# A change to a kernel

A Trainium2 kernel in raw Bass. Each change is traced through the code before it is run; then its result is given, and at the end why.

## The inputs

From the reference program:

~~~python
kernel_name = 'mk_cond_resid_d2_seqx_r4_fb6a28'
~~~

The reference program's inputs, by name, type and shape:

~~~text
x: float32 [4, 512, 256]
cond_1024: float32 [4, 256]
L0_cond_w_q: float32 [256, 256]
L0_cond_b_q: float32 [256]
L0_cond_w_k: float32 [256, 256]
L0_cond_b_k: float32 [256]
L0_cond_w_v: float32 [256, 256]
L0_cond_b_v: float32 [256]
L0_cond_w_o: float32 [256, 256]
L0_cond_b_o: float32 [256]
L0_cond_w_f1: float32 [256, 1024]
L0_cond_b_f1: float32 [1024]
L0_cond_w_f2: float32 [1024, 256]
L0_cond_b_f2: float32 [256]
L0_cond_w_ada: float32 [256, 1536]
L0_cond_b_ada: float32 [1536]
L1_cond_Wx: float32 [256, 1024]
L1_cond_Wh: float32 [256, 1024]
L1_cond_b: float32 [1024]
~~~

## The kernel

This version passes the check below. Parts that the changes do not touch are left out, as marked.

~~~python
import math
from contextlib import ExitStack
import numpy as np
import concourse.bass as bass
from concourse import mybir
F32 = mybir.dt.float32
F16 = mybir.dt.float16
I32 = mybir.dt.int32
ALU = mybir.AluOpType
ACT = mybir.ActivationFunctionType
AX = mybir.AxisListType
B, T, D, H, FF, P = 4, 512, 256, 16, 1024, 128
HD = D // H
KD = D // P
KF = FF // P
NB = T // P
NT = B * NB
HP = H // 2
GC = 4 * D // P
EPS, LN_EPS = 1e-7, 1e-6
MAX_TANH = float(np.float32(1.0 - 1e-5))
REACH = float(np.arctanh(np.float64(MAX_TANH)))
def _beta(a, b):
    return math.exp(math.lgamma(a) + math.lgamma(b) - math.lgamma(a + b))
HEAD = _beta(HD / 2, 0.5) / _beta(D / 2, 0.5)
TINY = 1e-30
QK_UP = 256.0
V_UP = 4096.0
H_UP = 2.0 ** 14
SERIES_BELOW = 0.01
class Chain:
    def __init__(self, eng, sem, held, per_round):
        self.eng, self.sem, self.held, self.per_round, self.base, self.n = eng, sem, held, per_round, 0, 0
    def round(self, number):
        self.base, self.n = (number - 1) * self.per_round, 0
    def link(self, ins):
        self.n += 1
        ins.then_inc(self.sem, 1)
        self.eng.wait_ge(self.sem, self.base + self.n)
        self.eng.sem_inc(self.held, 1)
    def send(self, ins):
        self.n += 1
        ins.then_inc(self.sem, 1)
    def full(self):
        assert self.n == self.per_round, (self.n, self.per_round)
NUMBERS = 800
FIRST = -150
PAUSE = 65
ROW_TILE = 64
SETTLE = 13
HEADS = B * NB * H
BATCHED = 2 * B * H
MERGED_AHEAD = 6
BEFORE_STEPS = -82
CONVERT_AT = (7, 12, 13, 15, 16, 17, 18, 23, 24, 25, 26, 27, 28, 29, 30, 31)
RING = 32
# ... lines 57 to 63 stand in the diff
    block = n // (B * H)
    i = n % (B * H)
    return (FIRST + i, BEFORE_STEPS + i, 46 + 2 * i, 174 + 2 * i)[block]
def merged_slot(k):
# ... lines 68 to 73 stand in the diff
    [(merged_slot(k) + SETTLE, 0, ("merged", k)) for k in range(NT)] +
    [(RING * n - PAUSE + 1, 2, ("rows", n)) for n in range(NT)] +
# ... lines 76 to 81 stand in the diff
    attention(g)
    for k in range(NT):
        if 0 <= g - merged_slot(k) <= SETTLE:
            merged(k, g - merged_slot(k))
    newest = (g + PAUSE) // RING
    for n in (newest - 1, newest):
        if 0 <= n < NT and g + PAUSE - RING * n < ROW_TILE:
            post(n, g + PAUSE - RING * n)
    if g > RING and g % RING == 4:
        out(g // RING - 1)
def bass_hyperbolic_block_then_lstm(nc, x, cond, w_q, b_q, w_k, b_k, w_v, b_v, w_o, b_o, w_f1, b_f1, w_f2, b_f2,
                                    w_ada, b_ada, w_x, w_h, b_l, out):
    ctx = ExitStack()
    with ctx:
        def sb(name, shape, dt=F32):
            return ctx.enter_context(nc.sbuf_tensor(name, shape, dt))
        def sem(name):
            return ctx.enter_context(nc.semaphore(name))
        wo = sb("wo", [P, KD, D])
        wf1 = sb("wf1", [P, KD, FF])
        wf2 = sb("wf2", [P, KF, D])
        wx = sb("wx", [P, KD, 4 * D])
        wh16 = sb("wh16", [P, 2, KD, 4 * D], F16)
        bo = sb("bo", [P, D])
        bf1c = sb("bf1c", [P, KF])
        bf2 = sb("bf2", [P, D])
        blc = sb("blc", [P, GC])
        blc2 = sb("blc2", [P, GC])
        badac = sb("badac", [P, 6 * KD])
        ident = sb("ident", [P, P])
        ident16 = sb("ident16", [P, P], F16)
        ones = sb("ones", [P, P])
        adac = sb("adac", [P, 2 * KD, B])
        rows = sb("rows", [P, 4, D])
        cst = sb("cst", [P, 3, NT])
        big1 = sb("big1", [P, 8])
        sc = sb("sc", [P, NUMBERS])
        unit = sb("unit", [P, GC])
        h0c = sb("h0c", [P, GC, B])
        kap = sb("kap", [P, NT])
        kmn = sb("kmn", [P, NT])
        mv6 = sb("mv6", [P, 3, 6])
        mv = sb("mv", [P, NT, 2])
        mv1 = sb("mv1", [P, 2])
        nfrow = sb("nfrow", [1, P])
        c0T = sb("c0T", [P, KD, B])
# ... lines 128 to 132 left out
        oT = sb("oT", [P, 2, KD, NB, B, RING])
        xr = sb("xr", [P, 3, D])
        X = sb("X", [P, 3, D])
        hs = sb("hs", [P, 2, KD, B, RING])
        w32 = sb("w32", [P, 8, T])
        weights = w32[:, 4:8, :].rearrange("p m t -> p (m t)").bitcast(F16).rearrange("p (m w t) -> p m w t", m=4, w=2)
        zeros = sb("zeros", [P, D], F16)
# ... lines 140 to 145 left out
        xw = arena[:, 0:2 * RING * GC * B].rearrange("p (g b t) -> p g b t", g=GC, b=B)
        fT = arena[:, 2048:3072].rearrange("p (c t) -> p c t", c=KF)
        fsq = arena[:, 3072:4096].rearrange("p (c t) -> p c t", c=KF)
# ... lines 149 to 155 left out
        XT = XTf.rearrange("p (k t) -> p k t", k=KD)
# ... lines 157 to 180 left out
        psum = ctx.enter_context(nc.psum_tensor("psum", [P, 8, 512], F32))
        bank = [psum[:, i, :] for i in range(8)]
        pF, pO, pA = bank[5], bank[6], bank[7]
        pV, pM, pP = bank[2], bank[3], bank[4]
# ... lines 185 to 189 left out
        def hold(eng, name, value):
            eng.wait_ge(s[name], value)
# ... lines 192 to 203 left out
        def clip(ch, dst, nsq, w, a, b, done=None):
# ... lines 205 to 207 left out
            last = g.tensor_scalar(dst, b, REACH, 1.0, ALU.mult, ALU.min)
            if done is None:
                ch.link(last)
            else:
                last.then_inc(done, 1)
        def row_ratio(ch, n):
            g = nc.gpsimd
            m, var, nsq = mv1[:, 0:1], mv1[:, 1:2], one(f"x2q{n % 2}")
            ch.link(g.tensor_scalar(one("tb"), m, m, var, ALU.mult, ALU.add))
            ch.link(g.tensor_scalar(nsq, one("tb"), float(D), None, ALU.mult))
            power(ch, one("ta"), nsq, HALF_UP, 1)
            ch.send(g.tensor_scalar(one("nd1"), one("ta"), EPS, None, ALU.max))
            ch.link(g.tensor_scalar(one("nc1"), one("ta"), EPS, MAX_TANH, ALU.max, ALU.min))
            ch.link(g.tensor_scalar(one("tb"), one("nc1"), -1.0, 1.0, ALU.mult, ALU.add))
            power(ch, one("tc"), one("tb"), DOWN, 1)
            g.tensor_scalar(one("z1"), one("nc1"), 1.0, one("tc"), ALU.add, ALU.mult).then_inc(s["n_z"], 1)
        def row_series(ch):
            g = nc.gpsimd
            ch.send(g.tensor_scalar(one("z2"), one("z1"), 2.0, None, ALU.mult))
            ch.send(g.tensor_tensor(one("ndi"), one("nd1"), cst[:, DOWN, 0:1], ALU.pow))
            ch.send(g.tensor_scalar(one("negm"), mv1[:, 0:1], -1.0, None, ALU.mult))
            ch.send(g.tensor_copy(one("varn"), mv1[:, 1:2]))
            ch.link(g.tensor_tensor(one("nn"), one("nc1"), one("nc1"), ALU.mult))
            ch.send(g.tensor_scalar(one("small"), one("nn"), SERIES_BELOW, None, ALU.is_lt))
            ch.link(g.tensor_scalar(one("ser"), one("nn"), 1.0 / 9, 1.0 / 7, ALU.mult, ALU.add))
            for term in (1.0 / 5, 1.0 / 3, 1.0):
                ch.link(g.tensor_scalar(one("ser"), one("ser"), one("nn"), term, ALU.mult, ALU.add))
        def row_scale(ch, done):
            g = nc.gpsimd
            ch.send(g.tensor_scalar(one("la"), one("lE"), -2.0, one("z2"), ALU.mult, ALU.add))
            ch.link(g.tensor_tensor(one("lb"), one("z1"), one("lE"), ALU.add))
            power(ch, one("lc"), one("lb"), DOWN, 1)
            ch.link(g.tensor_scalar(one("L1"), one("la"), one("lc"), one("ly"), ALU.mult, ALU.add))
            ch.link(g.tensor_scalar(one("lam"), one("L1"), one("ndi"), 0.5, ALU.mult, ALU.mult))
            ch.link(g.tensor_tensor(one("ta"), one("ser"), one("lam"), ALU.subtract))
            ch.link(g.tensor_scalar(one("lamf"), one("ta"), one("small"), one("lam"), ALU.mult, ALU.add))
            ch.link(g.tensor_tensor(one("tb"), one("lamf"), one("lamf"), ALU.mult))
            ch.link(g.tensor_scalar(one("tc"), one("tb"), one("varn"), LN_EPS, ALU.mult, ALU.add))
            power(ch, one("ta"), one("tc"), HALF_DOWN, 1)
            g.tensor_tensor(one("kapn"), one("lamf"), one("ta"), ALU.mult).then_inc(done, 1)
        CHUNK = (0, 1, 6, 7, 2, 3, 4, 5)
        UNIT = (0.5,) * 2 + (1.0,) * 2 + (0.5,) * 4
        GROUP_ROWS = (bank[6][:, 0:D], bank[6][:, D:2 * D])
        GATE_BANKS = ((pA, 0, 4), (pF, 4, 2), (pO, 6, 2))
        def gate_cols(which, r):
# ... lines 253 to 258 stand in the diff
        W1 = 2 * HD + 1
        def x_of(n):
            return xr[:, n % 3, :]
        def X_of(n):
            return X[:, n % 3, :]
        block = ctx.enter_context(nc.Block())
        @block.sync
        def _(sp):
            sp.dma_start(c0, cond).then_inc(s["ld_c"], 16)
            for j in range(NB):
                sp.dma_start(xin[:, B * j:B * (j + 1), :], x[:, j * P:(j + 1) * P, :].rearrange("b p d -> p b d")).then_inc(s[f"ld_x{j}"], 16)
            for i, w in enumerate((w_q, w_k, w_v)):
                sp.dma_start(wqkv[:, :, i, :], w.rearrange("(k p) n -> p k n", p=P)).then_inc(s["ld_q"], 16)
            sp.dma_start(wo[:], w_o.rearrange("(k p) n -> p k n", p=P)).then_inc(s["ld_w"], 16)
            sp.dma_start(wf1[:], w_f1.rearrange("(k p) n -> p k n", p=P)).then_inc(s["ld_w"], 16)
            sp.dma_start(wf2[:], w_f2.rearrange("(k p) n -> p k n", p=P)).then_inc(s["ld_w"], 16)
            sp.dma_start(wx[:], w_x.rearrange("(k p) n -> p k n", p=P)).then_inc(s["ld_w"], 16)
            sp.dma_start(bf1c[:], b_f1.rearrange("(c p) -> p c", p=P), allow_slow_non_contiguous=True).then_inc(s["ld_w"], 16)
            sp.dma_start(blc[:], b_l.rearrange("(c p) -> p c", p=P), allow_slow_non_contiguous=True).then_inc(s["ld_w"], 16)
            def load_rows(n):
                for b in range(B):
                    sp.dma_start(xr[RING * b:RING * (b + 1), n % 3, :], x[b, RING * n:RING * (n + 1), :]).then_inc(s[f"ld_r{n % 3}"], 16)
            for n in range(3):
                load_rows(n)
            for n in range(NT):
                if n + 3 < NT:
                    sp.wait_ge(s["n_X"], n + 1)
                    load_rows(n + 3)
                sp.wait_ge(s["o_s"], n + 1)
                for b in range(B):
                    sp.dma_start(out[b, RING * n:RING * (n + 1), :], ot[n % 2][RING * b:RING * (b + 1), :]).then_inc(s[f"o_d{n % 2}"], 16)
            for i in range(2):
                sp.wait_ge(s[f"o_d{i}"], 16 * B * NT // 2)
        @block.gpsimd
        def _(pool):
            g = nc.gpsimd
            g.memset(ones[:], 1.0).then_inc(s["pchain"], 1)
            hold(pool, "pchain", 1)
            g.affine_select(out=ident[:], in_=ones[:], compare_op=ALU.is_equal, fill=0.0, base=0,
                            pattern=[[-1, P]], channel_multiplier=1).then_inc(s["pchain"], 1)
            hold(pool, "pchain", 2)
            g.tensor_copy(ident16[:], ident[:]).then_inc(s["consts"], 1)
            for i, e in enumerate((-0.5, 0.5, -1.0)):
                g.memset(cst[:, i, :], e).then_inc(s["pchain"], 1)
            hold(pool, "pchain", 5)
            for i, ((lo, hi), which) in enumerate((tiles, which) for tiles in (FIRST_TILES, LAST_TILES) for which in (HALF_UP, HALF_DOWN)):
# ... lines 305 to 355 left out
            def mobius_arg(ch, p, done):
# ... lines 357 to 362 left out
                g.tensor_scalar(N("ar"), N("cd"), N("n2i"), N("s1"), ALU.mult, ALU.mult).then_inc(s[done], 1)
            def mobius_factors(ch, p, nsq_x, done):
# ... lines 365 to 373 left out
                g.tensor_tensor(N("al"), N("cu"), N("den"), ALU.mult).then_inc(s[done], 1)
                g.tensor_scalar(N("be"), N("fac"), N("nb"), N("den"), ALU.mult, ALU.mult).then_inc(s[done], 1)
# ... lines 376 to 387 left out
            def post(n, r):
# ... lines 389 to 421 left out
                if r == 50:
                    hold(pool, "n_xa2", n + 1)
                    hold(pool, "n_th2", n + 1)
                    mobius_factors(ch, "B", one(f"x2q{n % 2}"), "n_ab2")
# ... lines 426 to 428 left out
        def _(pe):
            mm, tr = nc.tensor.matmul, nc.tensor.transpose
# ... lines 431 to 436 left out
            for c in range(2 * KD):
                for kc in range(KD):
                    last = mm(bank[1][:, c * B:(c + 1) * B], wada[:, kc, c * P:(c + 1) * P], c0T[:, kc, :],
# ... lines 440 to 448 left out
            def row_norm(k):
# ... lines 450 to 452 left out
                for c in range(KD):
                    last = mm(bank[1][:, 0:1], usq[:, c, :], ones[:, 0:1], start=c == 0, stop=c == KD - 1)
                last.then_inc(s["p_n"], 1)
            def linears(k):
# ... lines 457 to 461 left out
                for i in range(3):
                    for kc in range(KD):
                        last = mm(bank[2 + i][:, 0:D], uT[:, k % 2, kc, :], wqkv[:, kc, i, :], start=kc == 0, stop=kc == KD - 1,
                                  skip_group_check=True)
                last.then_inc(s["p_mm"], 1)
            def heads_turned(k):
# ... lines 468 to 470 left out
                for hp in range(HP):
                    last = tr(half_words(5)[:, hp * P:(hp + 1) * P],
                              stack[:, 2 * hp:2 * hp + 2, :, :].rearrange("p h a e -> p (h a e)"), ident16[:])
# ... lines 474 to 477 left out
                for hp in range(HP):
                    last = tr(half_words(7)[:, hp * P:(hp + 1) * P],
                              qstack[:, 2 * hp:2 * hp + 2, :, :].rearrange("p h a e -> p (h a e)"), ident16[:])
                last.then_inc(s["p_qT"], 1)
            def between_turns(turn):
# ... lines 483 to 485 left out
                if turn == 1:
                    pe.wait_ge(s["pk"], 2)
                    mm(bank[6][:, 256:257], ones[0:1, :], big1[0:1, 4:5], start=True, stop=True, skip_group_check=True).then_inc(s["wmax"], 1)
                if turn in (3, 4, 6, 7):
                    i = (3, 4, 6, 7).index(turn)
# ... lines 491 to 495 left out
                    for kc in range(KD):
                        last = mm(GROUP_ROWS[i % 2], c0R[:, kc, :, :].rearrange("p b t -> p (b t)"), wada[:, kc, part * D:(part + 1) * D],
                                  start=kc == 0, stop=kc == KD - 1, skip_group_check=True)
                    last.then_inc(s["gp"], 1)
                if 9 <= turn < 13:
# ... lines 501 to 503 left out
                    for gi in (2 * (turn - 9), 2 * (turn - 9) + 1):
                        c = CHUNK[gi]
                        for kc in range(KD):
                            last = mm(bank[6][:, gi * B:(gi + 1) * B], wh[:, kc, c * P:(c + 1) * P], c0T[:, kc, :],
                                      start=kc == 0, stop=kc == KD - 1, skip_group_check=True)
# ... lines 509 to 521 left out
            for i in range(6):
                mm(pO[:, 0:D], ident16[:], zeros[:], start=True, stop=True, skip_group_check=True)
# ... lines 524 to 528 left out
            SCORE_BANKS = (bank[0], bank[1], pF, pO)
            def scores(m):
# ... lines 531 to 533 left out
                pe.wait_ge(s["t_e"], m - 1)
                for kc in range(NB):
                    last = mm(bank[m % 2][:, kc * P:(kc + 1) * P], kT[part, b, hp, kc * P:(kc + 1) * P],
                              qTs[part, k, hp, :], start=True, stop=True, skip_group_check=True)
                last.then_inc(s["t_S"], 1)
            def paired_scores(m):
                k, hp = m // H, m % H // 2
                if m >= 4:
                    pe.wait_ge(s["t_e"], m - 2)
                for kc in range(NB):
                    for half in range(2):
                        part = slice(64 * half, 64 * half + 64)
                        last = mm(SCORE_BANKS[m % 4 + half][:, kc * P:(kc + 1) * P], kT[part, k % B, hp, kc * P:(kc + 1) * P],
                                  qTs[part, k, hp, :], start=True, stop=True, skip_group_check=True)
                last.then_inc(s["t_S"], 2)
            def weighted(m):
                k, h = m // H, m % H
                pe.wait_ge(s["t_l"], 2 * (m - BATCHED) + 2)
                if m == BATCHED:
                    pe.wait_ge(s["c_lo"], NT)
                if m % 8 == 0:
                    pe.wait_ge(s["t_u"], 2 * B + (m - BATCHED) // 8)
                for kc in range(NB):
                    for wl in range(2):
                        last = mm(pV[:, h % 8 * W1:(h % 8 + 1) * W1], weights[:, m % 4, wl, kc * P:(kc + 1) * P], vs16[:, k % B, kc, h, :],
                                  start=kc == 0 and wl == 0, stop=kc == NB - 1 and wl == 1, skip_group_check=True)
                last.then_inc(s["t_AV"], 1)
            def four_weighted(first, half):
                k = first // H
                if half == 0:
                    pe.wait_ge(s["t_e"], first + 4)
                    if first % H == 0 and k >= 2:
                        pe.wait_ge(s["t_u"], k - 1)
                for kc in (2 * half, 2 * half + 1):
                    for m in range(first, first + 4):
                        h = m % H
                        last = mm(SUM_BANKS[k % 2][32 * (h % 4):32 * (h % 4) + HD + 1, h // 4 * P:(h // 4 + 1) * P], vs[:, k % B, kc, h, :],
                                  w32[:, m % 8, kc * P:(kc + 1) * P], start=kc == 0, stop=kc == NB - 1, skip_group_check=True)
# ... lines 572 to 575 left out
                for i in range(4):
                    last = tr(SUM_BANKS[k % 2][:, i * P:(i + 1) * P], oc[:, i * P:(i + 1) * P], ident[:])
                last.then_inc(s["t_T"], 1)
            def attention(t):
                for half in range(2):
                    m = HEAD_AT.get(t - 6 - 2 * half, HEADS)
                    if m < BATCHED and m % 4 == 0:
                        four_weighted(m, half)
                m = HEAD_AT.get(t - 7, HEADS)
                if m < BATCHED and m % H == H - 1:
                    turned_back(m // H)
                m = HEAD_AT.get(t, HEADS)
                if m < BATCHED and m % 2 == 1:
                    paired_scores(m - 1)
                if HEAD_AT.get(t - 5, 0) >= BATCHED:
                    weighted(HEAD_AT[t - 5])
                if BATCHED <= m < HEADS:
                    scores(m)
            def wait_pM(use, n):
                before = PM_ORDER.index((use, n)) - 1
                if before >= 0:
                    kind, i = PM_ORDER[before]
                    read, each = PM_READ[kind]
                    pe.wait_ge(s[read], each * (i + 1))
            def merged(k, r):
                if r == SETTLE:
                    pe.wait_ge(s["m_oS"], k + 1)
                    wait_pM("merged", k)
                    for c in range(KD):
                        last = tr(pM[:, c * P:(c + 1) * P], oS[:, c * P:(c + 1) * P], ident[:])
                    last.then_inc(s["m_oT"], 1)
            def post(n, r):
                if r in (1, 2):
                    kc = r - 1
                    if kc == 0:
                        pe.wait_ge(s["m_oc"], B * (n // B + 1))
                        wait_pM("rows", n)
                    last = mm(pM[:, 0:D], oT[:, n // B % 2, kc, n % B, :, :].rearrange("p b t -> p (b t)"), wo[:, kc, :], start=kc == 0, stop=kc == KD - 1,
                              skip_group_check=True)
                    if kc == KD - 1:
                        last.then_inc(s["n_wo"], 1)
                if r == 25:
                    pe.wait_ge(s["n_us"], n + 1)
                    if n >= 1:
                        pe.wait_ge(s["n_Xc"], n)
                        pe.wait_ge(s["n_a2"], n)
# ... lines 622 to 638 stand in the diff
                        if kc == KF - 1:
                            last.then_inc(s["n_f2"], 1)
                if 38 <= r < 42:
                    if r == 38:
                        wait_pM("norm", n)
                    pe.wait_ge(s["n_fsq"], 2 * n + 1 + (r - 38) // 2)
                    for c in (2 * (r - 38), 2 * (r - 38) + 1):
                        last = mm(pM[0:1, 0:P], ones[:, 0:1], fsq[:, c, :], start=c == 0, stop=c == KF - 1, skip_group_check=True)
                    if r == 41:
                        last.then_inc(s["n_nf"], 1)
                if r == 42:
                    pe.wait_ge(s["n_nfr"], n + 1)
                    mm(pM[:, D:D + 1], nfrow[0:1, :], ones[0:1, 0:1], start=True, stop=True, skip_group_check=True).then_inc(s["n_nft"], 1)
                if r == 56:
                    pe.wait_ge(s["n_X"], n + 1)
                    for c in range(KD):
                        last = tr(pP[:, c * P:(c + 1) * P], X_of(n)[:, c * P:(c + 1) * P], ident[:])
                    last.then_inc(s["n_XT"], 1)
                for gi in range(GC):
                    if r == GATES_AT[gi]:
# ... lines 659 to 669 stand in the diff
                n = i // RING
                pe.wait_ge(s["n_xc"], GC * n + GC)
                if i == 0:
                    pe.wait_ge(s["l_x0"], 1)
                    pe.wait_ge(s["w_lo"], GC)
                    pe.wait_ge(s["t_u"], 2 * B)
                at_ = i % (2 * RING)
                for (bk, g0, w), read in zip(GATE_BANKS, ("l_gA", "l_gF", "l_gO")):
                    if i > 0:
                        pe.wait_ge(s[read], i)
                    mm(bk[:, 0:ROUND * w * B * 2].rearrange("p (t c e) -> p c t e", t=ROUND, e=2)[:, :, :, 0], ident[:],
                       xw[:, g0:g0 + w, :, at_:at_ + ROUND].rearrange("p g b t -> p (g b) t"), start=True, stop=True, skip_group_check=True)
            def gate_products(which, r):
                bk, g0, w = GATE_BANKS[which]
                for c in range(w):
                    cols = gate_cols(which, r)[:, c * B:(c + 1) * B, :]
                    for kc in range(KD):
                        for half in range(2):
                            last = mm(cols, wh16[:, half, kc, (g0 + c) * P:(g0 + c + 1) * P], hl[:, :, kc, :, 2].rearrange("p e b -> p b e"),
                                      start=False, stop=c == w - 1 and kc == KD - 1 and half == 1, skip_group_check=True)
                return last
            def step(i):
                if i % ROUND == 0:
                    put_round(i)
                pe.wait_ge(s["l_lo"], i + 1)
                gate_products(0, i % ROUND).then_inc(s["l_A"], 1)
                gate_products(1, i % ROUND).then_inc(s["l_F"], 1)
                gate_products(2, i % ROUND).then_inc(s["l_O"], 1)
            def out_rows(n):
                pe.wait_ge(s["l_hs"], RING * (n + 1))
                wait_pM("out", n)
                for kc in range(KD):
                    last = tr(pM[:, kc * P:(kc + 1) * P], hs[:, n % 2, kc, :, :].rearrange("p b t -> p (b t)"), ident[:])
                last.then_inc(s["o_T"], 1)
            def beside(t):
                cols = 264 * (t - 5 in HEAD_AT) + 256 * (t in HEAD_AT) + 256 * (t % RING == 4 and t > RING) + 2048 * ((t + 1) % ROUND == 0)
                for k in range(NT):
# ... lines 707 to 716 stand in the diff
                while lacking > 0:
                    n = min(D, max(lacking, 32))
                    mm(pF[:, D:D + n], ident16[:], zeros[:, 0:n], start=False, stop=False, skip_group_check=True)
                    lacking -= n
            for t in range(FIRST, T):
# ... lines 722 to 727 stand in the diff
                    keep_busy(t)
            out_rows(NT - 1)
        @block.scalar
        def _(act):
            A = nc.scalar.activation
            act.dma_start(wada, w_ada.rearrange("(k p) n -> p k n", p=P)).then_inc(s["ld_c"], 16)
            act.dma_start(badac[:], b_ada.rearrange("(c p) -> p c", p=P), allow_slow_non_contiguous=True).then_inc(s["ld_c"], 16)
            for i, bias in enumerate((b_q, b_k, b_v)):
                act.dma_start(bqkv[:, i, :], bias.partition_broadcast(P)).then_inc(s["ld_bq"], 16)
            act.dma_start(wh, w_h.rearrange("(k p) n -> p k n", p=P)).then_inc(s["ld_h"], 16)
            act.dma_start(bo[:], b_o.partition_broadcast(P)).then_inc(s["ld_b"], 16)
            act.dma_start(bf2[:], b_f2.partition_broadcast(P)).then_inc(s["ld_b"], 16)
            for i, part in enumerate((2, 5, 4, 3)):
                act.dma_start(rows[:, i, :], b_ada[part * D:(part + 1) * D].partition_broadcast(P)).then_inc(s["ld_b"], 16)
            nc.scalar.preload_act_table_set("natural_log_exp_and_others")
            def logs(tiles, number):
                lo, hi = tiles
                act.wait_ge(s["ln1z"], number)
                A(num(f"kL{lo}", hi - lo), num(f"kz{lo}", hi - lo), ACT.Ln).then_inc(s["lnr"], 1)
            def normed(k):
                if k >= 1:
                    act.wait_ge(s["p_xT"], k)
                if k == 0 or k == B:
                    act.wait_ge(s["ln1"], 1 + k // B)
                A(xn[:], xin[:, k, :], ACT.Identity, scale=kap[:, k:k + 1], bias=kmn[:, k:k + 1]).then_inc(s["p_xn"], 1)
            def modulated(k):
                b = k % B
                act.wait_ge(s["p_xT"], k + 1)
                if k == 0:
                    act.wait_ge(s["ada_s"], 1)
                if k >= 2:
                    act.wait_ge(s["p_mm"], k - 1)
                for c in range(KD):
                    last = A(uT[:, k % 2, c, :], bank[0][:, c * P:(c + 1) * P], ACT.Identity, scale=adac[:, KD + c, b:b + 1], bias=adac[:, c, b:b + 1])
                last.then_inc(s["p_uT"], 1)
                act.wait_ge(s["p_uT"], k + 1)
                if k >= 1:
                    act.wait_ge(s["p_n"], k)
                A(usq[:, :, :], uT[:, k % 2, :, :], ACT.Square).then_inc(s["p_usq"], 1)
            def squares(k):
                act.wait_ge(s["p_lin"], k + 1)
                if k >= 1:
                    act.wait_ge(s["p_s1"], k)
                A(tmp[:, 0:3 * D], lin_of(k).rearrange("p a d -> p (a d)"), ACT.Square).then_inc(s["p_sq"], 1)
            def roots(k):
# ... lines 773 to 785 left out
            def high_half(gi):
                c = CHUNK[gi]
                if gi == 0:
                    act.wait_ge(s["unit_s"], 1)
                A(wh16[:, 0, :, gi * P:(gi + 1) * P], wh[:, :, c * P:(c + 1) * P], ACT.Copy,
                  scale=big1[:, 6:7] if UNIT[gi] == 1.0 else big1[:, 5:6]).then_inc(s["w_hi"], 1)
            logs(FIRST_TILES, 1)
            normed(0)
            for turn in range(-2, NT + 2):
# ... lines 795 to 808 left out
                if 4 <= turn < 4 + GC:
# ... lines 810 to 813 left out
            def attention(t):
                scale = 1.0 / (math.sqrt(HD) * QK_UP * QK_UP)
                m = HEAD_AT.get(t, HEADS)
                if m < BATCHED and m % 2 == 1:
                    for n in (m - 1, m):
# ... lines 819 to 821 left out
                        A(w32[:, n % 8, :], (bank[0], bank[1], pF, pO)[n % 4], ACT.Exp, scale=scale).then_inc(s["t_e"], 1)
                m = HEAD_AT.get(t - 6, HEADS)
                if m < BATCHED and m % H == H - 1:
# ... lines 825 to 830 left out
                if n >= BATCHED:
                    act.wait_ge(s["t_AV"], max(n - 3, BATCHED))
                    A(weights[:, n % 4, 0, :], bank[n % 2], ACT.Exp, scale=scale).then_inc(s["t_e"], 1)
                if BATCHED <= m < HEADS:
                    act.wait_ge(s["t_S"], m + 1)
                    if m >= BATCHED + 4:
                        act.wait_ge(s["t_l"], 2 * (m - BATCHED) - 6)
                    else:
                        act.wait_ge(s["t_AV"], BATCHED)
                    A(w32[:, m % 4, :], bank[m % 2], ACT.Exp, scale=scale).then_inc(s["t_E"], 1)
                if t in CONVERT_AT:
                    i = CONVERT_AT.index(t)
                    A(vs16[:, i % B, i // B, :, 0:HD], vs[:, i % B, i // B, :, 0:HD], ACT.Copy).then_inc(s["c_hi"], 1)
            def merged(k, r):
# ... lines 845 to 847 left out
                        act.wait_ge(s["m_ss"], k)
                    A(osq[:], uo[:, k % 2, :], ACT.Square).then_inc(s["m_sq"], 1)
                if r == SETTLE:
                    act.wait_ge(s["m_oT"], k + 1)
                    j, b = k // B, k % B
                    if k == 0:
                        act.wait_ge(s["w_lo"], GC)
                    if j >= 2:
                        act.wait_ge(s["n_wo"], B * (j - 1))
                    A(oT[:, j % 2, :, :, b, :], pM[:, 0:D].rearrange("p (c w t) -> p c w t", c=KD, t=RING), ACT.Copy).then_inc(s["m_oc"], 1)
            def post(n, r):
                if r == 2:
                    if n >= 1:
                        act.wait_ge(s["n_nu"], n)
                        act.wait_ge(s["n_ab"], 2 * n)
                    act.wait_ge(s[f"ld_r{n % 3}"], 16 * B * (n // 3 + 1))
                    A(trB, x_of(n), ACT.Square, accum_out=one("xq")).then_inc(s["n_xq"], 1)
                if r == 3:
                    act.wait_ge(s["n_v"], n + 1)
                    if n >= 1:
                        act.wait_ge(s["n_n2"], n)
                    A(trA, vA, ACT.Square, accum_out=one("n1A")).then_inc(s["n_n1"], 1)
                if r == 4:
                    act.wait_ge(s["n_ga"], n + 1)
                    act.wait_ge(s["n_n1"], n + 1)
                    A(trA, gaA, ACT.Square, accum_out=one("n2A")).then_inc(s["n_n2"], 1)
                if r == 6:
                    act.wait_ge(s["n_ar"], n + 1)
                    A(one("thA"), one("arA"), ACT.Tanh).then_inc(s["n_th"], 1)
                if r == 9:
                    act.wait_ge(s["n_ab"], 2 * n + 1)
                    if n >= 3:
                        act.wait_ge(s["o_s"], n - 2)
                    A(X_of(n), x_of(n), ACT.Copy, scale=one("alA")).then_inc(s["n_w"], 1)
                if r == 16:
                    act.wait_ge(s["n_y"], n + 1)
                    A(one("lE"), one("ly"), ACT.Exp).then_inc(s["n_E"], 1)
                if r == 22:
                    act.wait_ge(s["n_un"], n + 1)
                    act.wait_ge(s["n_xq"], n + 1)
                    A(trB, un, ACT.Square, accum_out=one("nun")).then_inc(s["n_nu"], 1)
                if r == 24:
                    act.wait_ge(s["n_su"], n + 1)
                    act.wait_ge(s["n_nu"], n + 1)
                    A(un, un, ACT.Copy, scale=one("sun")).then_inc(s["n_us"], 1)
# ... lines 893 to 901 stand in the diff
                if r in (37, 39):
                    half = (r - 37) // 2
                    act.wait_ge(s["n_fc"], KF * n + 4 + 4 * half)
                    if n >= 1:
                        act.wait_ge(s["n_nf"], n)
                    A(fsq[:, 4 * half:4 * half + 4, :], fT[:, 4 * half:4 * half + 4, :], ACT.Square).then_inc(s["n_fsq"], 1)
                if r == 45:
                    act.wait_ge(s["n_a2"], n + 1)
                    if n >= 1:
                        act.wait_ge(s["n_n3"], n)
                    A(trC, a2, ACT.Square, accum_out=one("n1B"))
                if r == 46:
                    act.wait_ge(s["n_ga2"], n + 1)
                    A(trD, gaB, ACT.Square, accum_out=one("n2B")).then_inc(s["n_n3"], 1)
                if r == 49:
                    act.wait_ge(s["n_ar2"], n + 1)
                    A(one("thB"), one("arB"), ACT.Tanh).then_inc(s["n_th2"], 1)
                if r == 56:
                    act.wait_ge(s["n_XT"], n + 1)
# ... lines 921 to 928 stand in the diff
                act.wait_ge(s["l_gA"], m)
                A(tA[:], gA[:], ACT.Tanh, scale=down).then_inc(s["l_tA"], 1)
                act.wait_ge(s["l_gF"], m)
                A(cmul[:, :, 1], gF[:], ACT.Tanh, scale=down).then_inc(s["l_tF"], 1)
                act.wait_ge(s["l_gO"], m)
                A(tO[:], gO[:], ACT.Tanh, scale=down).then_inc(s["l_tO"], 1)
                act.wait_ge(s["l_c"], m)
                A(tC, cnew[:, :, 2], ACT.Tanh, scale=0.5).then_inc(s["l_tC"], 1)
            for t in range(FIRST, T):
                if t >= 0:
                    step(t)
                pieces(t, attention, merged, post, lambda n: None)
        @block.vector
        def _(v):
            d = nc.vector
            d.memset(vs[:, :, :, :, HD:HD + 1], V_UP).then_inc(s["l_init"], 1)
            d.memset(ot3[:], 0.0).then_inc(s["dinit"], 1)
            d.memset(hl[:], 0.0).then_inc(s["dinit"], 1)
            v.wait_ge(s["dinit"], 2)
            d.memset(hl[:, 0, :, :, 0], -1.0).then_inc(s["dinit"], 1)
            d.memset(zeros[:], 0.0).then_inc(s["dinit"], 1)
            v.sem_inc(s["l_lo"], 1)
            d.memset(cmul[:, :, 0], 0.0).then_inc(s["dinit"], 1)
            d.memset(cmul[:, :, 2], 0.5).then_inc(s["dinit"], 1)
            d.memset(cadd[:], 0.0).then_inc(s["dinit"], 1)
            v.wait_ge(s["dinit"], 7)
            nv = 0
            def link(ins):
                nonlocal nv
                nv += 1
                ins.then_inc(s["vchain"], 1)
                v.wait_ge(s["vchain"], nv)
            def statistics(first, last):
                nonlocal nv
                before = nv
                for k in range(first, last + 1):
                    if k < last:
                        if k % B == 0:
                            v.wait_ge(s[f"ld_x{k // B}"], 16)
                        if k >= first + 3:
                            v.wait_ge(s["vchain"], before + 2 * (k - first) - 3)
                        d.bn_stats(mv6[:, k % 3, :], xin[:, k, :]).then_inc(s["vchain"], 1)
                        nv += 1
                    if k > first:
                        v.wait_ge(s["vchain"], before + max(1, 2 * (k - first) - 2))
# ... lines 974 to 976 left out
            def norms(tiles, part):
                lo, hi = tiles
                w, number = hi - lo, (FIRST_TILES, LAST_TILES).index(tiles)
# ... lines 980 to 1019 left out
            d.tensor_copy(c0R, c0T[:].unsqueeze(3).to_broadcast([P, KD, B, RING])).then_inc(s["c0t_s"], 1)
# ... lines 1021 to 1087 left out
            def between_turns(turn):
# ... lines 1089 to 1094 left out
                if turn == 2:
# ... lines 1096 to 1098 left out
                    for g0 in range(GC):
# ... lines 1100 to 1124 left out
            d.tensor_tensor(h0c[:], bank[6][:, 0:GC * B].rearrange("p (g b) -> p g b", b=B), unit[:].unsqueeze(2).to_broadcast([P, GC, B]), ALU.mult)
# ... lines 1126 to 1131 left out
            v.wait_ge(s["w_hi"], GC)
            for gi, c in enumerate(CHUNK):
                d.scalar_tensor_tensor(wh16[:, 1, :, gi * P:(gi + 1) * P], wh[:, :, c * P:(c + 1) * P],
                                       big1[:, 6:7] if UNIT[gi] == 1.0 else big1[:, 5:6], wh16[:, 0, :, gi * P:(gi + 1) * P],
                                       ALU.mult, ALU.subtract).then_inc(s["w_lo"], 1)
            def low_weights(m, half):
                part = slice(half * T // 2, (half + 1) * T // 2)
                v.wait_ge(s["t_e"], m + 1)
                d.tensor_tensor(weights[:, m % 4, 1, part], w32[:, m % 4, part], weights[:, m % 4, 0, part], ALU.subtract).then_inc(s["t_l"], 1)
            def attention(t):
                for half in (1, 0):
                    m = HEAD_AT.get(t - 2 - half, 0)
                    if m >= BATCHED:
                        low_weights(m, half)
                m = HEAD_AT.get(t - 7, HEADS)
                if m < BATCHED and m % H == H - 1:
# ... lines 1148 to 1156 left out
                if m >= BATCHED and m % 8 == 7:
# ... lines 1158 to 1166 left out
                if t - 1 in CONVERT_AT:
                    i = CONVERT_AT.index(t - 1)
# ... lines 1169 to 1222 left out
            def rows_clip(dst, nsq, a, b, done):
                ask(d.tensor_scalar(a, nsq, TINY, None, ALU.max))
                d.tensor_scalar(dst, b, REACH, 1.0, ALU.mult, ALU.min).then_inc(s[done], 1)
            def rows_arg(p, done):
# ... lines 1227 to 1230 left out
                d.tensor_scalar(N("ar"), N("cd"), N("n2i"), N("s1"), ALU.mult, ALU.mult).then_inc(s[done], 1)
            def rows_factors(p, nsq_x, done):
# ... lines 1233 to 1241 left out
                d.tensor_tensor(N("al"), N("cu"), N("den"), ALU.mult).then_inc(s[done], 1)
                d.tensor_scalar(N("be"), N("fac"), N("nb"), N("den"), ALU.mult, ALU.mult).then_inc(s[done], 1)
            def post_ahead(n, r):
# ... lines 1245 to 1298 left out
                if r == 50:
                    v.wait_ge(s["n_xa2"], n + 1)
                    v.wait_ge(s["n_th2"], n + 1)
                    rows_factors("B", one(f"x2q{n % 2}"), "n_ab2")
            def post(n, r):
                if ahead(n, r):
                    post_ahead(n, r)
                if r == 2:
# ... lines 1307 to 1309 left out
                    d.tensor_tensor(vA, pM[:, 0:D], bo[:], ALU.add).then_inc(s["n_v"], 1)
# ... lines 1311 to 1341 left out
                if r == 41:
                    v.wait_ge(s["n_nf"], n + 1)
                    d.tensor_copy(nfrow[0:1, :], pM[0:1, 0:P]).then_inc(s["n_nfr"], 1)
                if r == 42:
                    v.wait_ge(s["n_nft"], n + 1)
                    d.tensor_copy(one("nfn"), pM[:, D:D + 1]).then_inc(s["n_nfc"], 1)
                if r == 44:
# ... lines 1349 to 1352 left out
                    d.scalar_tensor_tensor(a2, pP[:, 0:D], one("sfn"), bf2[:], ALU.mult, ALU.add).then_inc(s["n_a2"], 1)
# ... lines 1354 to 1356 left out
                if r == 46:
                    v.wait_ge(s["n_ga2"], n + 1)
                    v.wait_ge(s["n_xa"], min(n + 2, NT))
                    if n >= 1:
                        v.wait_ge(s["n_ab2"], 2 * n)
                    d.scalar_tensor_tensor(spare, X_of(n), 1.0, gaB, ALU.mult, ALU.mult, accum_out=one("xaB")).then_inc(s["n_xa2"], 1)
                if r == 54:
                    v.wait_ge(s["n_ab2"], 2 * n + 1)
                    d.scalar_tensor_tensor(X_of(n), X_of(n), one("alB"), x_of(n), ALU.mult, ALU.add).then_inc(s["n_x3"], 1)
                if r == 55:
                    v.wait_ge(s["n_x3"], n + 1)
                    v.wait_ge(s["n_ab2"], 2 * n + 2)
                    d.scalar_tensor_tensor(X_of(n), gaB, one("beB"), X_of(n), ALU.mult, ALU.add).then_inc(s["n_X"], 1)
            def step(i):
# ... lines 1371 to 1392 left out
                n = i // RING
                d.tensor_tensor(hs[:, n % 2, :, :, i % RING], by_k(oU), by_k(tC), ALU.mult).then_inc(s["l_hs"], 1)
            def out_rows(n):
# ... lines 1396 to 1398 left out
                d.scalar_tensor_tensor(ot[n % 2], pM[:, 0:D], 1.0 / H_UP, X_of(n), ALU.mult, ALU.add).then_inc(s["o_s"], 1)
            v.wait_ge(s["p_kT"], NT)
            v.wait_ge(s["p_qT"], NT)
            for t in range(FIRST, T):
                if t == 0:
                    v.wait_ge(s["n_xc"], GC)
                    v.wait_ge(s["h0_s"], 1)
                    d.tensor_tensor(xw[:, :, :, 0], xw[:, :, :, 0], h0c[:], ALU.add).then_inc(s["l_x0"], 1)
# ... lines 1407 to 1427 left out
~~~

## The check

Each version is built for the chip and then run in the instruction-level simulator with its race detector on. The run must end, and the outputs must be finite and agree with the reference within bounds. A version can fail by a data race, a semaphore race, a deadlock, NaN or inf, wrong values, a read of memory that it has not written, or a refusal by the build. The simulator fills memory that was never written with NaN and refuses most reads of bytes that still belong to an earlier tile.

## Change 1, to the kernel above

~~~diff
--- before.py
+++ after.py
@@ -57,7 +57,9 @@
 ROUND = 16
 LN2 = math.log(2.0)
 WF1_AT = (26, 27, 28, 29, 30, 32, 33, 34)
+WF1_NEAR_START = (32, 33, 33, 34, 34, 35, 35, 36)
 WF2_AT = (35, 36, 37, 42, 42, 43, 43, 44)
+WF2_NEAR_START = (37, 38, 39, 42, 42, 43, 43, 44)
 GATES_AT = (57, 58, 59, 60, 61, 62, 63, 63)
 BESIDE, RAISE, HEADS_END = 2640, 4500, 330
 def head_slot(n):
@@ -68,6 +70,7 @@
     if k < MERGED_AHEAD:
         return head_slot(H * k + H - 1) + 9
     return RING * (k - MERGED_AHEAD) + 18 if k < 2 * B else head_slot(H * k + H - 1) + 6
+WARM_UP = {-18: ("n_xa2", 1, 32), -14: ("n_ab2", 2, 8), -10: ("n_x3", 1, 4)}
 HEAD_AT = {head_slot(n): n for n in range(HEADS)}
 PM_READ = {"merged": ("m_oc", 1), "rows": ("n_v", 1), "norm": ("n_nfc", 1), "gates": ("n_xc", GC), "out": ("o_s", 1)}
 PM_ORDER = [use for slot, rank, use in sorted(
@@ -76,6 +79,10 @@
     [(RING * n - PAUSE + 38, 1, ("norm", n)) for n in range(NT)] +
     [(RING * n - PAUSE + 57, 1, ("gates", n)) for n in range(NT)] +
     [(RING * n + RING + 4, 3, ("out", n)) for n in range(NT)])]
+def wf1_at(n):
+    return WF1_NEAR_START if n == 1 else WF1_AT
+def wf2_at(n):
+    return WF2_NEAR_START if n == 1 else WF2_AT
 def ahead(n, r):
     return RING * n - PAUSE + r < 0
 def pieces(g, attention, merged, post, out):
@@ -253,6 +260,10 @@
             bk, g0, n = GATE_BANKS[which]
             return bk[:, r * n * B * 2:(r + 1) * n * B * 2].rearrange("p (c e) -> p c e", e=2)
         WLOADS = 6
+        def gate_rows(n, gi):
+            if n == 0:
+                return (pM, pP)[gi % 2][:, gi // 2 % 2 * P:(gi // 2 % 2 + 1) * P]
+            return pM[:, gi % 4 * P:(gi % 4 + 1) * P]
         def lin_of(k):
             return (lin_even, lin_odd)[k % 2]
         FIRST_TILES, LAST_TILES = (0, B), (B, NT)
@@ -622,17 +633,21 @@
                     for c in range(KD):
                         last = tr(pP[:, c * P:(c + 1) * P], un[:, c * P:(c + 1) * P], ident[:])
                     last.then_inc(s["n_uT"], 1)
-                if r in WF1_AT:
-                    c = WF1_AT.index(r)
+                for c in range(KF):
+                    if r != wf1_at(n)[c]:
+                        continue
                     pe.wait_ge(s["n_uc"], n + 1)
-                    if c > 0:
-                        pe.wait_ge(s["n_fc"], KF * n + c)
+                    first = wf1_at(n).index(r)
+                    if first > 0:
+                        pe.wait_ge(s["n_fc"], KF * n + first)
+                    if n == 1 and c == 0:
+                        pe.wait_ge(s["n_xc"], GC)
                     for kc in range(KD):
                         last = mm(pP[:, c % 4 * P:(c % 4 + 1) * P], wf1[:, kc, c * P:(c + 1) * P], uT[:, 0, kc, :],
                                   start=kc == 0, stop=kc == KD - 1, skip_group_check=True)
                     last.then_inc(s["n_f"], 1)
                 for kc in range(KF):
-                    if r == WF2_AT[kc]:
+                    if r == wf2_at(n)[kc]:
                         if kc == 0:
                             pe.wait_ge(s["n_fc"], KF * n + KF)
                         last = mm(pP[:, 0:D], fT[:, kc, :], wf2[:, kc, :], start=kc == 0, stop=kc == KF - 1, skip_group_check=True)
@@ -659,11 +674,15 @@
                         if gi == 0:
                             pe.wait_ge(s["n_Xc"], n + 1)
                             wait_pM("gates", n)
-                        elif GATES_AT[gi - 1] < r:
+                        elif n == 0 and gi >= 2:
+                            pe.wait_ge(s["n_xc"], gi - 1)
+                        elif n > 0 and GATES_AT[gi - 1] < r:
                             pe.wait_ge(s["n_xc"], GC * n + gi)
+                        if n == 0 and gi == 1:
+                            pe.wait_ge(s["n_uc"], 2)
                         c = CHUNK[gi]
                         for kc in range(KD):
-                            last = mm(pM[:, gi % 4 * P:(gi % 4 + 1) * P], wx[:, kc, c * P:(c + 1) * P], XT[:, kc, :],
+                            last = mm(gate_rows(n, gi), wx[:, kc, c * P:(c + 1) * P], XT[:, kc, :],
                                       start=kc == 0, stop=kc == KD - 1, skip_group_check=True)
                         last.then_inc(s["n_g"], 1)
             def put_round(i):
@@ -707,10 +726,10 @@
                     cols += 256 * (t - merged_slot(k) == SETTLE)
                 for r in ((t + PAUSE) % RING, (t + PAUSE) % RING + RING):
                     if r < ROW_TILE and 0 <= (t + PAUSE - r) // RING < NT:
-                        cols += 1024 * ((r in (1, 2)) + (38 <= r < 42) + (r in WF1_AT) + WF2_AT.count(r) + GATES_AT.count(r)) + 256 * (r in (25, 56))
+                        cols += 1024 * ((r in (1, 2)) + (38 <= r < 42) + wf1_at((t + PAUSE - r) // RING).count(r) + wf2_at((t + PAUSE - r) // RING).count(r) + GATES_AT.count(r)) + 256 * (r in (25, 56))
                 return cols
             def keep_busy(t):
-                wanted = RAISE if t < 4 or t % 64 == 23 and t < HEADS_END else BESIDE
+                wanted = RAISE if t < 2 or t % 64 == 23 and t < HEADS_END else BESIDE
                 lacking = wanted - beside(t)
                 if lacking > 0:
                     pe.wait_ge(s["l_gF"], t + 1)
@@ -722,6 +741,11 @@
                 if t >= 0:
                     step(t)
                 pieces(t, attention, merged, post, out_rows)
+                if t in WARM_UP:
+                    done, value, products = WARM_UP[t]
+                    pe.wait_ge(s[done], value)
+                    for i in range(products):
+                        mm(pF[:, 0:D], ident16[:], zeros[:], start=True, stop=True, skip_group_check=True)
                 if t < FIRST + 8:
                     mm(pP[:, 0:D], ident16[:], zeros[:], start=True, stop=True, skip_group_check=True)
                 if 0 <= t < T - 1:
@@ -893,9 +917,10 @@
                 if r == 25:
                     act.wait_ge(s["n_uT"], n + 1)
                     A(uT[:, 0, :, :].rearrange("p c t -> p (c t)"), pP[:, 0:D], ACT.Copy).then_inc(s["n_uc"], 1)
-                if r in WF1_AT:
-                    c = WF1_AT.index(r)
-                    act.wait_ge(s["n_f"], KF * n + c + 1)
+                for c in range(KF):
+                    if r != wf1_at(n)[c]:
+                        continue
+                    act.wait_ge(s["n_f"], KF * n + c + 1 + wf1_at(n)[c + 1:].count(r))
                     if n >= 1 and c == 0:
                         act.wait_ge(s["n_f2"], n)
                     A(fT[:, c, :], pP[:, c % 4 * P:(c % 4 + 1) * P], ACT.Identity, bias=bf1c[:, c:c + 1]).then_inc(s["n_fc"], 1)
@@ -921,8 +946,8 @@
                     A(XTf, pP[:, 0:D], ACT.Copy).then_inc(s["n_Xc"], 1)
                 for gi in range(GC):
                     if r == GATES_AT[gi]:
-                        act.wait_ge(s["n_g"], GC * n + gi + 1 + GATES_AT[gi + 1:].count(r))
-                        A(xw[:, gi, :, n % 2 * RING:(n % 2 + 1) * RING], pM[:, gi % 4 * P:(gi % 4 + 1) * P].rearrange("p (b t) -> p b t", b=B),
+                        act.wait_ge(s["n_g"], GC * n + gi + 1 + (GATES_AT[gi + 1:].count(r) if n > 0 else 0))
+                        A(xw[:, gi, :, n % 2 * RING:(n % 2 + 1) * RING], gate_rows(n, gi).rearrange("p (b t) -> p b t", b=B),
                           ACT.Identity, scale=unit[:, gi:gi + 1], bias=blc2[:, gi:gi + 1]).then_inc(s["n_xc"], 1)
             def step(i):
                 m = i + 1
~~~

### Trace

1. Hunks in order.
- Constants: adds WF1_NEAR_START and WF2_NEAR_START.
- WARM_UP: at t = -18, -14, -10, names n_xa2, n_ab2, n_x3 and 32, 8, 4 products.
- wf1_at and wf2_at: the special tables apply to n == 1 only.
- gate_rows: for n == 0 the gates alternate pM (bank 3) and pP (bank 4); otherwise pM.
- PE post: pairs of WF1 products in pP, with waits on n_fc and n_xc.
- PE gates: new waits on n_xc and n_uc.
- beside and keep_busy: column counts, and RAISE for t < 2.
- PE main loop: warm-up products into pF[:, 0:D] (bank 5).
- ACT WF1 and gate reads: new n_f and n_g counts, and the gate_rows source.

2. Times. Tile n, piece r, runs at t = 32n - 65 + r. Tile 0 has r=46 at -19, r=56 at -9, r=57 at -8 and r=63 at -2. Tile 1 has r=25 at -8, r=32 at -1, r=37 at 4 and r=44 at 11. At one t, tile 0 comes before tile 1.

3. Gates of tile 0: can PE write a bank that ACT still reads? The blocks are gi0 pM 0:128, gi1 pP 0:128, gi2 pM 128:256, gi3 pP 128:256, then gi4 to gi7 repeat these. For gi >= 2, `pe.wait_ge(s["n_xc"], gi - 1)`: gi2 waits 1 (gate 0 read), gi3 waits 2, gi7 waits 6 (gate 5 read). The same bank was last used by gi-2, whose read is covered. Gates 6 and 7 share r=63 but lie in different banks. ACT waits n_g >= gi+1 for tile 0, so each block is complete before its read.

4. First use of pP by a gate: what is live there? XT of tile 0 sits there at -9, and gate 0 waits n_Xc >= 1. At -8 PE also turns `un` of tile 1 into pP, and ACT copies it out with n_uc. Gate 1 at -7 has `pe.wait_ge(s["n_uc"], 2)`, which is tile 1's copy. ACT reaches that copy after its gate 0 read, which needs only n_g >= 1, already issued by PE. No cycle and no overlap.

5. WF1 of tile 1. r=32: c=0, waits n_uc >= 2 and n_xc >= 8, so all gate reads of pP are finished. r=33: c=1,2, first=1, waits n_fc >= 9. ACT waits n_f >= 8+1+1+1 = 11 for c=1 and 11 for c=2, so it reads after both products. r=34: c=3,4, n_fc >= 11; r=35: c=5,6, n_fc >= 13; r=36: c=7, n_fc >= 15. Every earlier reader of bank 4 is done before each pair. For other tiles the values in WF1_AT are distinct, so first == c and the counts are the old ones.

6. WF2 of tile 1: r=37 waits n_fc >= 16, then accumulates in pP[:, 0:256] through r=44. Norm products at 38 to 41 use pM. Tile 2 is at r=5 to 12 then and does not use pP. ACT's squares at r=37 and 39 wait n_fc 12 and 16, met by then. uT[:, 0] is rewritten only at t=24, behind n_uT, which PE signals after these products in its program order.

7. keep_busy still writes pF columns 256 and up after l_gF; only the amount changes. Its `start=False` is untouched.

8. Warm-up at -18: who last used pF? head_slot(127) = -82 + 63 = -19, so at -19 PE runs paired_scores(126). SCORE_BANKS[126 % 4 + 0] is pF, and all four 128-column blocks are written. ACT at -19 runs `A(w32[:, n % 8, :], (bank[0], bank[1], pF, pO)[n % 4], ACT.Exp, ...)` for n=126, reading pF in full, and then increments t_e to 127. The warm-up writes pF[:, 0:256], the same bytes.

9. Does PE know of that read before -18's products? paired_scores(126) waits t_e >= 124. At -18, attention: t-6 = -24 is head 122, no group; t-8 = -26 is head 120, so four_weighted(120, 1), which has no wait because half is 1. t-7 is head 121, nothing. merged has no slot there (k=5 ended at -29, k=6 starts at 18). post(0, 47) and post(1, 15) do nothing on PE. The first wait covering head 126 is four_weighted(124, 0), `t_e >= 128`, at t-6 = -22, that is t = -16. This is two slots after the warm-up.

10. Could `pe.wait_ge(s["n_xa2"], 1)` carry the order indirectly? VectorE increments n_xa2 at r=46, t=-19, after n_ga2 >= 1 and n_xa >= 2; for n=0 it does not wait n_ab2. n_ga2 follows n_a2 of r=44; ACT's own r=46 only waits for n_ga2 and comes after the exp in ACT's stream. n_n3, which would follow the exp on ACT, is not waited for. The printed VectorE attention has nothing for the -19 exp: its reading for heads 112 to 127 comes at -12. The n_ga2 and n_xa producers are left out; nothing printed ties them to t_e 127. The chain therefore proves a2 and its products, not the exp read of bank 5.

11. Consequence: ACT may be reading pF while PE writes zeros there with start=True. That is a write against a read of the same bytes, and on this chip also a bank collision; the Trainium skill's PSUM page says TensorE writing and ScalarE reading one bank and quadrant at once raises an error, with no arbitration. The FIFO of each engine gives nothing across engines.

12. Remaining warm-ups. At -14 and -10 the t_e >= 128 wait of -16 already stands ahead in PE's stream, so pF is free. Cycles: n_xa2 (from -19), n_ab2 (r=50, -15) and n_x3 (r=54, -11) come from slots before the PE waits, with ACT's tanh at -16 between; VectorE's use at -12 needs PE's turn-back at -12, before -10. No deadlock shows. The operands ident16 and zeros are those of an existing product.

13. Weighing: the gate and WF1/WF2 rearrangement holds. The first warm-up does not order its pF write after the exp of head 126. Actual timing might separate them (four_weighted(120, 1) stands between), so values could well survive, but the race detector should object. Hidden producers of n_ga2 or n_xa are the only way out. The forecast is a data race on bank 5 near t = -18.

Verdict before the run: it fails with a data race (chance of passing: 23 in 100).

### Result

The version failed with a data race.

~~~text
PsumBankConflict: PSUM bank conflict (core 0): PE WRITE(psum) and the earlier Activation READ(psum) both use PSUM bank 5, partitions 0-31, and nothing orders them: the earlier instruction is Activation instruction #337 and engine PE is only synchronized with Activation instructions through #333.
Prior Instruction I-30571 : ACT Activation wait:S[s_t_AV]>=119 out=[dt.float32@w32_set+3072:[[4096, 128], [1, 512]]] in=[dt.float32@psum_set+2560:[[4096, 128], [1, 512]], 0, 0.000003814697265625, 0] func=ActivationFunctionType.Exp  update:S[s_t_e]++1
Current Instruction I-5383 :  PE Matmult wait:S[s_n_xa2]>=1 out=[dt.float32@psum_set+2560:[[4096, 128], [1, 256]]] in=[dt.float16@zeros_set:[[256, 128], [1, 256]], dt.float16@ident16_set:[[128, 128], [1, 128]]] start_tensor_calc=True stop_tensor_calc=True tile_size=(128, 128) tile_position=(0, 0) 
~~~

## Trying a fix

Steps 8 to 11 found it. The message's Activation reads bank 5 (psum offset 2560) into `w32` offset 3072, slot 6: the exp of head 126. The PE Matmult waiting `s_n_xa2` >= 1 is the warm-up at t = -18. A repair can supply a `t_e` wait before it.

~~~diff
--- before.py
+++ after.py
@@ -744,4 +744,5 @@
                 if t in WARM_UP:
                     done, value, products = WARM_UP[t]
+                    pe.wait_ge(s["t_e"], BATCHED)
                     pe.wait_ge(s[done], value)
                     for i in range(products):
~~~

ScalarE raises `t_e` to 127 at the exp of head 126 and to 128 at head 127, both at t = -19, so a wait for `BATCHED` puts every early read of pF before the warm-up. Their scores are already issued by PE, so no cycle appears; the same count is awaited at t = -16. At -14 and -10 the wait is redundant. The rearranged gates and WF1 products traced clean; a fault tied to left-out lines remains the main risk. Chance of passing: 88 in 100.

The patched version passed the check.

The run confirms that the added `t_e` wait orders the first warm-up after the exp; the patched version was not run on a chip. It cures the fault and keeps the slots and product counts of `WARM_UP`. `BATCHED` asks one count more than the read of `pF` needs: 127 covers head 126, while 128 also orders the warm-up after head 127's exp, which reads `pO`. No other printed place needs mending. The gate and WF1/WF2 hunks were run only together, so the pass does not test each alone.

## Why change 1 failed

The deciding rule is that two engines must not use one PSUM bank and quadrant unordered. It is in the message and in the Trainium skill's PSUM page; by that page, if the two accesses meet in time, a chip raises `PSUM_COLLISION` and colliding reads mostly return wrong data. Before the change the read of `pF` was covered by a wait: in the printed lines, PE's next write of `pF` after `paired_scores(126)` was in `put_round(0)`, behind the `t_e` wait at t = -16.

The trace in hindsight. The forecast was right. Steps 8 and 9 decided it, and both hold. Step 10 rested on left-out producers of `n_ga2` and `n_xa`; the message settles that doubt, since PE is synchronized with Activation only through #333 while the Exp is #337. The patched version keeps the gate, WF1 and WF2 rearrangement that steps 3 to 6 closed, which supports those closures in the simulator.

To carry over. When filler products are added into a PSUM bank that another phase shares, find the last access by each other engine to the same bank and quadrant before the new slot. Then check that a wait already passed by the tensor engine covers that access, directly or through another engine, because a wait on some other recent event need not.
